# A change to a kernel

A Trainium2 kernel in raw Bass. Each change is traced through the code before it is run; then its result is given, and at the end why.

## The inputs

From the reference program:

~~~python
kernel_name = 'mk_recurrent_d1_jaxref_r8_dc89c3'
~~~

The reference program's inputs, by name, type and shape:

~~~text
L0_attn_x: float32 [8, 512, 128]
L0_attn_Wqkv: float32 [128, 384]
L0_attn_bqkv: float32 [384]
L0_attn_Wg: float32 [128, 341]
L0_attn_bg: float32 [341]
L0_attn_Wu: float32 [128, 341]
L0_attn_bu: float32 [341]
L0_attn_Wd: float32 [341, 128]
L0_attn_bd: float32 [128]
L0_attn_g1: float32 [128]
L0_attn_b1: float32 [128]
L0_attn_g2: float32 [128]
L0_attn_b2: float32 [128]
L0_ffn_cn_w1: float32 [128, 128]
L0_ffn_cn_b1: float32 [128]
L0_ffn_cn_w2: float32 [128, 64]
L0_ffn_cn_b2: float32 [64]
L0_ffn_cn_w3: float32 [64, 32]
L0_ffn_cn_b3: float32 [32]
L0_ffn_cn_w4: float32 [32, 1]
L0_ffn_cn_b4: float32 [1]
L0_ffn_gc_w1: float32 [128, 64]
L0_ffn_gc_b1: float32 [64]
L0_ffn_gc_w2: float32 [64, 32]
L0_ffn_gc_b2: float32 [32]
L0_ffn_gc_w3: float32 [32, 1]
L0_ffn_gc_b3: float32 [1]
L0_ffn_adaptive_range: float32 [1]
~~~

## The kernel

This version passes the check below. Parts that the changes do not touch are left out, as marked.

~~~python
from contextlib import ExitStack
import concourse.bass as bass
from concourse import mybir
F32 = mybir.dt.float32
F32R = mybir.dt.float32r
BF16 = mybir.dt.bfloat16
ALU = mybir.AluOpType
ACT = mybir.ActivationFunctionType
P = 128
BATCHES, SEQ, D = 8, 512, 128
TILES = SEQ // P
NTILE = BATCHES * TILES
HID = 2 * 512 // 3
CHUNKS = -(-HID // P)
CHUNK_ROWS = [min(P, HID - c * P) for c in range(CHUNKS)]
ACT_NORMS = 5
EARLY = 2
X1_SLOTS = {0: 5, 8: 6, 9: 7}
PAIRS = BATCHES // 2
CYCLES = 3
HALVES = ((0, 1), (2, 3))
SLOTS = CYCLES * PAIRS
LN_EPS, ATTN_EPS = 1e-5, 1e-6
BASE_COUPLING, W_GLOBAL, W_TOKEN = 0.1, 0.7, 0.3
BLK = D // 4
COLS = ["bq", "bk", "bv", "bd", "cn_b1", "cn_b2", "cn_b3", "cn_b4", "range", "gc_b1", "gc_b2", "gc_b3", "g1", "b1"] + \
    [f"bg{c}" for c in range(CHUNKS)] + [f"bu{c}" for c in range(CHUNKS)]
COL = {name: i for i, name in enumerate(COLS)}
SMALL = {"cn_w2": 64, "cn_w3": 64, "cn_w4": 4, "gc_w1": 64, "gc_w2": 32, "gc_w3": P, "eye": P}
SMALL_AT = {n: sum(list(SMALL.values())[:i]) for i, n in enumerate(SMALL)}
def gated_block(nc, x, w_first, w_small, w_ffn, w_down, cols, rows, out):
    x_dram = x.rearrange("b (p t) d -> b p (t d)", t=TILES)
    out_dram = out.rearrange("b (p t) d -> b p (t d)", t=TILES)
    with ExitStack() as ctx:
        def sb(name, shape, dt=F32):
            return ctx.enter_context(nc.sbuf_tensor(name, shape, dt))
        def sem(name):
            return ctx.enter_context(nc.semaphore(name))
        first_hi, first_lo = sb("first_hi", [P, 640], F32R), sb("first_lo", [P, 640], F32R)
        small = sb("small", [P, sum(SMALL.values())])
        ffn_hi, ffn_lo = sb("ffn_hi", [P, 2 * HID], F32R), sb("ffn_lo", [P, 2 * HID], F32R)
        wd = sb("wd", [P, CHUNKS, D])
        col = sb("col", [P, len(COLS)])
        row = sb("row", [P, 3 * D])
        bias3 = sb("bias3", [P, 384 + D], BF16)
        bias_col = sb("bias_col", [P, 4])
        bias_split = sb("bias_split", [P, 4, 4], BF16)
        eye_bf = sb("eye_bf", [P, P], BF16)
        ones_bf = sb("ones_bf", [P, SEQ], BF16)
        sign = sb("sign", [P, 1])
        minus_one = sb("minus_one", [P, 1])
        minus_half = sb("minus_half", [P, TILES])
        half_b4 = sb("half_b4", [P, 1])
        half_gb3 = sb("half_gb3", [P, 1])
        gain = sb("gain", [P, 2])
        bffn = sb("bffn", [P, 2 * CHUNKS])
        eye = small[:, SMALL_AT["eye"]:SMALL_AT["eye"] + P]
        def sm(name, rows_=P):
            return small[0:rows_, SMALL_AT[name]:SMALL_AT[name] + SMALL[name]]
# ... lines 60 to 63 left out
        pq = sb("pq", [P, NTILE, 2, D])
        r_tok = sb("r_tok", [P, NTILE, D])
        r_flat = r_tok[:, :, :].rearrange("p n d -> p (n d)")
        first_raw = r_flat[:, 0:640]
        ffn_raw = r_flat[:, 640:640 + 2 * HID]
        ffn_scaled = r_flat[:, 1344:1344 + 2 * HID]
        x1g = sb("x1g", [P, BATCHES, TILES, D])
        x1_hi, x1_lo = sb("x1_hi", [P, BATCHES, SEQ], F32R), sb("x1_lo", [P, BATCHES, SEQ], F32R)
        xT_hi, xT_lo = sb("xT_hi", [P, 2, SEQ], F32R), sb("xT_lo", [P, 2, SEQ], F32R)
        q_stage = sb("q_stage", [P, 2, 2, SEQ])
        eq, qf = q_stage[:, 0], q_stage[:, 1]
        h1 = q_stage
        ek, kf = sb("ek", [P, 3, D]), sb("kf", [P, 3, D])
        v1 = sb("v1", [P, 3, D + 1])
        kv_sb = sb("kv_sb", [P, 2, D + 1])
        u1, x1n = sb("u1", [P, 2, TILES, D]), sb("x1n", [P, 2, TILES, D])
        h2, h3 = sb("h2", [P, 2, SEQ]), sb("h3", [P, 2, SEQ // 2])
        pq_flat = pq[:, :, :, :].rearrange("p n a d -> p (n a d)")
        def in_pq(at, n):
            return pq_flat[:, at * SEQ:(at + n) * SEQ]
        hid = [in_pq(3 * i, 3).rearrange("p (c n) -> p c n", c=CHUNKS) for i in range(2)]
# ... lines 85 to 100 left out
        cpl = sb("cpl", [P, SLOTS, 2, TILES])
        ab = sb("ab", [P, PAIRS, 6, 2 * TILES])
        bank = [ctx.enter_context(nc.psum_tensor(f"bank{i}", [P, SEQ], F32)) for i in range(6)]
        bank67 = ctx.enter_context(nc.psum_tensor("bank67", [P, TILES, SEQ // 2], F32))
        ps_xT, ps_q, ps_k, ps_kv, ps_num = bank[0], bank[2], [bank[3], bank[4], bank[1]], bank[5], bank67
        ps_x1T = [bank[0][:], bank67[:, 2:4].rearrange("p a n -> p (a n)")]
        ps_h1, ps_h2 = [bank[3], bank[4]], [bank[1], bank[2]]
        ps_h3 = bank[5][:, 0:SEQ // 2]
        ps_bias = bank[1][:, 0:SEQ // 2].bitcast(BF16)
        ps_gf = bank[2][:, 0:3 * BATCHES].rearrange("p (a b) -> p a b", a=3)
        ps_bf = bank[5][:, 440:440 + 2 * CHUNKS]
        ps_z = bank67[:, 0, 0:SLOTS * 8].rearrange("p (s n) -> p s n", s=SLOTS)
        ps_gate = [bank[0][:], bank67[:, 2:4].rearrange("p a n -> p (a n)")]
        ps_up, ps_down = [bank[3], bank[4]], [bank[1], bank[2]]
        ps_last = [bank[2], bank67[:, 0], bank[0], bank[3]]
        ps_un = bank[5][:].rearrange("p (t d) -> p t d", t=TILES)
        ps_ax = bank67[:, 0:2].rearrange("p a n -> p (a n)").rearrange("p (t d) -> p t d", t=TILES)
        x_loaded = [sem(f"x_loaded{b}") for b in range(BATCHES)]
        first_loaded, small_loaded, ffn_loaded = sem("first_loaded"), sem("small_loaded"), sem("ffn_loaded")
        down_loaded, cols_loaded, rows_loaded = sem("down_loaded"), sem("cols_loaded"), sem("rows_loaded")
        sign_ready, first_hi_ready, centred = sem("sign_ready"), sem("first_hi_ready"), sem("centred")
        first_ready, bias_ready, ffn_ready, bffn_ps, bffn_ready = [
            sem(n) for n in ("first_ready", "bias_ready", "ffn_ready", "bffn_ps", "bffn_ready")]
        ffn_step, pool_const, cols_ready, consts_ready = sem("ffn_step"), sem("pool_const"), sem("cols_ready"), sem("consts_ready")
        eye_ready, split_ready, bias_ps, rstd0_ready = [
            sem(n) for n in ("eye_ready", "split_ready", "bias_ps", "rstd0_ready")]
        dve_step, pool_step = sem("dve_step"), sem("pool_step")
        st_ready, mv_ready, mean_ready = [[sem(f"{n}{i}") for i in range(3)] for n in ("st_ready", "mv_ready", "mean_ready")]
        rstd_ready = [None, sem("rstd_ready1"), sem("rstd_ready2")]
        xn_ready, tx_ready = sem("xn_ready"), sem("tx_ready")
        xT_ps, xT_hi_ready, xT_lo_ready = sem("xT_ps"), sem("xT_hi_ready"), sem("xT_lo_ready")
        q_ps, eq_ready, qf_ready = sem("q_ps"), sem("eq_ready"), sem("qf_ready")
        k_ps, ek_ready, kf_ready, v_ready, pq_ready = [sem(n) for n in ("k_ps", "ek_ready", "kf_ready", "v_ready", "pq_ready")]
# ... lines 134 to 139 left out
        r_ready, s_ready, cpl_ready, ab_ready, xa_ready, ax_ready, o_ready = [
            sem(n) for n in ("r_ready", "s_ready", "cpl_ready", "ab_ready", "xa_ready", "ax_ready", "o_ready")]
# ... lines 142 to 145 left out
        def gate_of(n):
            return bank[1] if n == 2 else ps_gate[n % 2]
        def up_of(n):
            return bank[2] if n == 2 else ps_up[n % 2]
        block = ctx.enter_context(nc.Block())
        @block.sync
        def _(sp):
            sp.dma_start(x_tok[:, 0], x_dram[0]).then_inc(x_loaded[0], 16)
            sp.dma_start(col[:], cols).then_inc(cols_loaded, 16)
            sp.dma_start(small[:], w_small).then_inc(small_loaded, 16)
            sp.dma_start(first_raw[:], w_first).then_inc(first_loaded, 16)
# ... lines 157 to 159 left out
            sp.dma_start(ffn_raw[:], w_ffn).then_inc(ffn_loaded, 16)
            sp.dma_start(wd[:], w_down).then_inc(down_loaded, 16)
            for b in range(3, BATCHES):
                sp.dma_start(x_tok[:, b], x_dram[b]).then_inc(x_loaded[b], 16)
# ... lines 164 to 174 left out
        def _(pool):
            steps = [0]
            def link(ins):
                steps[0] += 1
                ins.then_inc(pool_step, 1)
                pool.wait_ge(pool_step, steps[0])
            def power(i, b, tiles=range(TILES), half=0):
                pool.wait_ge(mean_ready[i], b + half + 1)
                ts = slice(tiles[0], tiles[-1] + 1)
                link(pool.tensor_scalar(ve[i][:, b, ts], mv[i][:, b, ts, 1], 1.0, LN_EPS, ALU.mult, ALU.add))
                return pool.tensor_tensor(rstd[i][:, b, ts], ve[i][:, b, ts], minus_half[:, ts], ALU.pow)
            def norm_x(b):
                link(power(0, b))
                for t in range(TILES):
                    last = pool.tensor_scalar(xn_tok[:, b, t], x_tok[:, b, t], nm[0][:, b, t:t + 1],
                                              rstd[0][:, b, t:t + 1], ALU.add, ALU.mult)
                last.then_inc(xn_ready, 1)
            def rstd_of(i, b):
                link(power(i, b))
                pool.tensor_tensor(nmr[i][:, b], nm[i][:, b], rstd[i][:, b], ALU.mult).then_inc(rstd_ready[i], 1)
            def finish(b):
                pool.wait_ge(un_ready, b + 1)
                pool.wait_ge(y_ready, b)
                pool.wait_ge(y_stored[b % 2], 16 * (b // 2))
                link(pool.tensor_tensor(yb[b % 2], un[b % 2], tx_tok[:, b], ALU.mult))
                pool.tensor_tensor(yb[b % 2], yb[b % 2], x_tok[:, b], ALU.add).then_inc(y_ready, 1)
            def norm_x1(b):
                pool.wait_ge(rstd_ready[1], b + 1)
                pool.wait_ge(x1n_ready, b)
                pool.wait_ge(x1T_ps, b - 1)
                pool.wait_ge(x1g_ready, b - 1)
                for t in range(TILES):
                    last = pool.tensor_scalar(x1n[:, b % 2, t], u1[:, b % 2, t], nm[1][:, b, t:t + 1],
                                              rstd[1][:, b, t:t + 1], ALU.add, ALU.mult)
                last.then_inc(x1n_ready, 1)
            def scale_x1(b):
                pool.wait_ge(x1n_ready, b + 1)
                if b == 0:
                    pool.wait_ge(rows_loaded, 16)
                pool.tensor_tensor(x1g[:, b], x1n[:, b % 2], row_g1.unsqueeze(1).to_broadcast([P, TILES, D]),
                                   ALU.mult).then_inc(x1g_ready, 1)
            def twist_x(b):
                pool.wait_ge(xn_ready, b + 1)
                for to, frm, s in ((0, 2, 1.0), (1, 3, -1.0), (2, 0, -1.0), (3, 1, 1.0)):
                    last = pool.tensor_scalar(tx_tok[:, b, :, to * BLK:(to + 1) * BLK],
                                              xn_tok[:, b, :, frm * BLK:(frm + 1) * BLK], s, 0.0, ALU.mult, ALU.add)
                last.then_inc(tx_ready, 1)
            def scalars_2(j):
                pool.wait_ge(cpl_ready, PAIRS + j + 1)
                c0, c1 = [cpl[:, j + PAIRS * n].rearrange("p a t -> p (a t)") for n in range(2)]
                a1, b1, t0 = [ab[:, j, i] for i in (0, 1, 4)]
                link(pool.tensor_tensor(t0, c0, c1, ALU.mult))
                pool.tensor_scalar(a1, t0, -1.0, 1.0, ALU.mult, ALU.add)
                link(pool.tensor_tensor(b1, c0, c1, ALU.add))
            def scalars_3(j):
                pool.wait_ge(cpl_ready, 2 * PAIRS + j + 1)
                c2 = cpl[:, j + 2 * PAIRS].rearrange("p a t -> p (a t)")
                a1, b1, a, b, t0, t1 = [ab[:, j, i] for i in range(6)]
                pool.tensor_tensor(t1, c2, b1, ALU.mult)
                link(pool.tensor_tensor(t0, c2, a1, ALU.mult))
                pool.tensor_tensor(a, a1, t1, ALU.subtract)
                pool.tensor_tensor(b, b1, t0, ALU.add).then_inc(ab_ready, 1)
            def gate_rows(b):
                pool.wait_ge(g_ready, b + 1)
                pool.tensor_tensor(tx_tok[:, b], xn_tok[:, b], row_g2.unsqueeze(1).to_broadcast([P, TILES, D]),
                                   ALU.mult)
                link(pool.tensor_tensor(xn_tok[:, b], xn_tok[:, b],
                                        row_b2.unsqueeze(1).to_broadcast([P, TILES, D]), ALU.mult))
                pool.tensor_tensor(x_tok[:, b], x_tok[:, b], xn_tok[:, b], ALU.add).then_inc(mn_ready, 1)
            pool.memset(minus_half[:], -0.5).then_inc(pool_const, 1)
            pool.wait_ge(pool_const, 1)
# ... lines 246 to 248 left out
            for b in range(BATCHES + 2):
# ... lines 250 to 255 left out
                if b - 2 >= ACT_NORMS:
                    norm_x1(b - 2)
                if 3 <= b < BATCHES + 1:
                    scale_x1(b - 3)
            for j in range(PAIRS):
                scalars_2(j)
            for j in range(PAIRS):
                scalars_3(j)
                if j < 2:
                    scale_x1(BATCHES - 2 + j)
            for b in range(BATCHES):
                gate_rows(b)
                if b == BATCHES - 1:
# ... lines 269 to 275 left out
        def _(act):
            def hi_x(b):
                act.wait_ge(xT_ps, b + 1)
                if b >= 2:
                    act.wait_ge(k_ps, TILES * (b - 1))
                act.activation(xT_hi[:, b % 2], ps_xT[:], ACT.Identity,
                               accum_out=sum_hi[:, b:b + 1]).then_inc(xT_hi_ready, 1)
            def exp_q(b):
                act.wait_ge(q_ps, b + 1)
                if b >= 2:
                    act.wait_ge(qf_ready, b - 1)
                act.activation(eq[:, b % 2], ps_q[:], ACT.Exp, bias=minus_one[:, 0:1]).then_inc(eq_ready, 1)
            def token_tile(n):
                act.wait_ge(k_ps, n + 1)
                if n >= 3:
                    act.wait_ge(kf_ready, n - 2)
                act.activation(ek[:, n % 3], ps_k[n % 3][:, 0:D], ACT.Exp, bias=minus_one[:, 0:1]).then_inc(ek_ready, 1)
                if n >= 3:
                    act.wait_ge(kv_ps, n - 2)
                act.copy(v1[:, n % 3, 0:D], ps_k[n % 3][:, D:2 * D]).then_inc(v_ready, 1)
                act.copy(pq[:, n].rearrange("p a d -> p (a d)"), ps_k[n % 3][:, 2 * D:4 * D]).then_inc(pq_ready, 1)
            def norm_1(b, tiles=range(TILES)):
                act.wait_ge(rstd_ready[1], b + 1)
                if b >= 2:
                    act.wait_ge(x1T_ps, b - 1)
                    act.wait_ge(x1g_ready, b - 1)
                for t in tiles:
                    last = act.activation(x1n[:, b % 2, t], u1[:, b % 2, t], ACT.Identity,
                                          scale=rstd[1][:, b, t:t + 1], bias=nmr[1][:, b, t:t + 1])
                if tiles[-1] == TILES - 1:
                    last.then_inc(x1n_ready, 1)
            def hi_x1(b):
                act.wait_ge(x1T_ps, b + 1)
                act.copy(x1_hi[:, b], ps_x1T[b // 7]).then_inc(x1_hi_ready, 1)
            def global_act(i):
                act.wait_ge(gf_ps, i + 1)
                if i == 2:
                    act.activation(gt[:], ps_gf[:, 2], ACT.Tanh, scale=0.5, bias=half_gb3[:, 0:1]).then_inc(gf_act, 1)
                else:
                    m, dst, name = ((64, gh1, "gc_b1"), (32, gh2, "gc_b2"))[i]
                    act.activation(dst[0:m], ps_gf[0:m, i], ACT.Gelu, scale=1.0 / SEQ if i == 0 else 1.0,
                                   bias=col[0:m, COL[name]:COL[name] + 1]).then_inc(gf_act, 1)
            def gelu_1(s, pars=(0, 1)):
                for par in pars:
                    m = 2 * s + par
                    act.wait_ge(h1_ps, m + 1)
                    if s >= 2:
                        act.wait_ge(h2_ps, s - 1)
                    act.activation(h1[:, s % 2, par], ps_h1[par][:], ACT.Gelu,
                                   scale=-1.0 if s >= 2 * PAIRS else 1.0, bias=col[:, COL["cn_b1"]:COL["cn_b1"] + 1]).then_inc(h1_ready, 1)
            def gelu_2(s):
                act.wait_ge(h2_ps, s + 1)
                if s >= 2:
                    act.wait_ge(h3_ps, s - 1)
                for ch in range(2):
                    cs = slice(ch * 256, (ch + 1) * 256)
                    act.activation(h2[:, s % 2, cs], ps_h2[s % 2][:, cs], ACT.Gelu,
                                   bias=col[:, COL["cn_b2"]:COL["cn_b2"] + 1]).then_inc(h2_ready, 1)
            def gelu_3(s):
                act.wait_ge(h3_ps, s + 1)
                if s >= 2:
                    act.wait_ge(z_ps, s - 1)
                act.activation(h3[:, s % 2], ps_h3, ACT.Gelu,
                               bias=col[:, COL["cn_b3"]:COL["cn_b3"] + 1]).then_inc(h3_ready, 1)
            def tanh_z(s):
                act.wait_ge(z_ps, s + 1)
                act.activation(tt[:, s].rearrange("p par (ch u) -> p u ch par", ch=2),
                               ps_z[:, s].rearrange("p (u ch par) -> p u ch par", u=2, ch=2), ACT.Tanh,
                               bias=half_b4[:, 0:1], scale=0.5).then_inc(tt_ready, 1)
            def scale_xn(b):
                act.wait_ge(ab_ready, b // 2 + 1)
                if b == EARLY:
                    act.wait_ge(tt_ready, SLOTS)
                else:
                    act.wait_ge(o_ready, b)
                for t in range(TILES):
                    i = TILES * (b % 2) + t
                    last = act.mul(ps_ax[:, t], xn_tok[:, b, t], ab[:, b // 2, 2, i:i + 1])
                last.then_inc(ax_ready, 1)
            def silu_o(b):
                act.wait_ge(o_ready, b + 1)
                act.activation(xn_tok[:, b], xn_tok[:, b], ACT.Silu).then_inc(g_ready, 1)
            def silu_gate(n):
                b, c = divmod(n, CHUNKS)
                act.wait_ge(gate_ps, n + 1)
                if n >= 2:
                    act.wait_ge(hid_ready, n - 1)
                if n == 0:
                    act.wait_ge(bffn_ready, 1)
                m = CHUNK_ROWS[c]
                act.activation(sg[n % 2][0:m], gate_of(n)[0:m], ACT.Silu,
                               bias=bffn[0:m, c:c + 1]).then_inc(sg_ready, 1)
            def norm_2(b):
                act.wait_ge(rstd_ready[2], b + 1)
                if b == BATCHES - 3:
                    act.wait_ge(y_ready, b - 1)
                elif b >= 1:
                    act.wait_ge(y_ready, b if b < BATCHES - 3 else b - 1)
                for t in range(TILES):
                    last = act.activation(un[b % 2][:, t] if b == BATCHES - 3 else ps_un[:, t], u2[b % 2][:, t],
                                          ACT.Identity, scale=rstd[2][:, b, t:t + 1], bias=nmr[2][:, b, t:t + 1])
                last.then_inc(un_ready, 1)
            act.wait_ge(small_loaded, 16)
            act.copy(eye_bf[:], eye).then_inc(eye_ready, 1)
            act.wait_ge(consts_ready, 1)
            act.wait_ge(sign_ready, 1)
# ... lines 382 to 432 left out
        def _(dve):
            steps = [0]
            def mark(ins):
                steps[0] += 1
                ins.then_inc(dve_step, 1)
                return ins
            def link(ins):
                mark(ins)
                dve.wait_ge(dve_step, steps[0])
            def measure(i, b, src, tiles=range(TILES)):
                for t in tiles:
                    last = dve.bn_stats(st[i][:, b, t], src[:, t])
                last.then_inc(st_ready[i], 1)
            def moments(i, b, tiles=range(TILES), half=0):
                dve.wait_ge(st_ready[i], b + half + 1)
                for t in tiles:
                    last = dve.bn_aggr(mv[i][:, b, t], st[i][:, b, t])
                last.then_inc(mv_ready[i], 1)
            def negate_mean(i, b, tiles=range(TILES), half=0):
                dve.wait_ge(mv_ready[i], b + half + 1)
                ts = slice(tiles[0], tiles[-1] + 1)
                dve.tensor_scalar(nm[i][:, b, ts], mv[i][:, b, ts, 0], -1.0, None, ALU.mult).then_inc(mean_ready[i], 1)
            def stats(i, b, src):
                measure(i, b, src)
                moments(i, b)
                negate_mean(i, b)
            def stats_x(b):
                dve.wait_ge(x_loaded[b], 16)
                stats(0, b, x_tok[:, b])
            def norm_first(b):
                dve.wait_ge(rstd0_ready, 1)
                for t in range(TILES):
                    last = dve.tensor_scalar(xn_tok[:, b, t], x_tok[:, b, t], nm[0][:, b, t:t + 1],
                                             rstd[0][:, b, t:t + 1], ALU.add, ALU.mult)
                last.then_inc(xn_ready, 1)
            def lo_x(b):
                dve.wait_ge(xT_hi_ready, b + 1)
                if b >= 2:
                    dve.wait_ge(k_ps, TILES * (b - 1))
                dve.scalar_tensor_tensor(out=xT_lo[:, b % 2], in0=ps_xT[:], scalar=1.0,
                                         in1=xT_hi[:, b % 2].bitcast(F32), op0=ALU.mult, op1=ALU.subtract,
                                         accum_out=sum_lo[:, b:b + 1]).then_inc(xT_lo_ready, 1)
            def feature_q(b):
                dve.wait_ge(eq_ready, b + 1)
                if b >= 2:
                    dve.wait_ge(num_ps, b - 1)
                dve.scalar_tensor_tensor(out=qf[:, b % 2], in0=eq[:, b % 2], scalar=1.0, in1=ps_q[:],
                                         op0=ALU.min, op1=ALU.max).then_inc(qf_ready, 1)
            def feature_k(n):
                dve.wait_ge(pq_ready, n + 1)
                if n >= 3:
                    dve.wait_ge(kv_ps, n - 2)
                dve.scalar_tensor_tensor(out=kf[:, n % 3], in0=ek[:, n % 3], scalar=1.0, in1=ps_k[n % 3][:, 0:D],
                                         op0=ALU.min, op1=ALU.max).then_inc(kf_ready, 1)
            def copy_kv(b):
                dve.wait_ge(kv_ps, TILES * (b + 1))
                if b >= 2:
                    dve.wait_ge(num_ps, b - 1)
                dve.tensor_copy(kv_sb[:, b % 2], ps_kv[:, 0:D + 1]).then_inc(kv_ready, 1)
            def add_eps(b):
                dve.wait_ge(num_ps, b + 1)
                dve.tensor_scalar(den[:, b], ps_num[:, :, D], ATTN_EPS, None, ALU.add).then_inc(den_ready, 1)
            def invert_den(b):
                dve.wait_ge(den_ready, b + 1)
                dve.reciprocal(rden[:, b], den[:, b]).then_inc(rden_ready, 1)
            def attend(b):
                dve.wait_ge(rden_ready, b + 1)
                if b >= 2:
                    dve.wait_ge(x1n_ready, b - 1)
                for t in range(TILES):
                    last = dve.scalar_tensor_tensor(out=u1[:, b % 2, t], in0=ps_num[:, t, 0:D],
                                                    scalar=rden[:, b, t:t + 1], in1=xn_tok[:, b, t],
                                                    op0=ALU.mult, op1=ALU.add)
                last.then_inc(u1_ready, 1)
            def measure_u1(b):
                dve.wait_ge(u1_ready, b + 1)
                measure(1, b, u1[:, b % 2])
            def stats_u1(b):
                measure_u1(b)
                moments(1, b)
                negate_mean(1, b)
            def lo_x1(b):
                dve.wait_ge(x1_hi_ready, b + 1)
                dve.tensor_tensor(x1_lo[:, b], ps_x1T[b // 7], x1_hi[:, b].bitcast(F32), ALU.subtract).then_inc(x1_lo_ready, 1)
            def coupling(s):
                j = s % PAIRS
                dve.wait_ge(tt_ready, s + 1)
                if s == 0:
                    dve.wait_ge(base_ready, 1)
                dve.scalar_tensor_tensor(out=cpl[:, s], in0=tt[:, s], scalar=gain[:, 1:2],
                                         in1=base[:, 2 * j:2 * j + 2].unsqueeze(2).to_broadcast([P, 2, TILES]),
                                         op0=ALU.mult, op1=ALU.add).then_inc(cpl_ready, 1)
            def next_r(s):
                cycle, j = divmod(s, PAIRS)
                dve.wait_ge(cpl_ready, s + 1)
                for i in range(2 * TILES):
# ... lines 529 to 538 left out
                    if i % TILES == TILES - 1:
                        ins.then_inc(r_ready, 1)
            def minus_s(b):
                j, par = divmod(b, 2)
                dve.wait_ge(r_ready, b + 1)
                for t in range(TILES):
                    n = TILES * b + t
                    last = dve.scalar_tensor_tensor(out=pq[:, n, 1], in0=pq[:, n, 0], scalar=cpl[:, j, par, t:t + 1],
                                                    in1=pq[:, n, 1], op0=ALU.mult, op1=ALU.subtract)
                last.then_inc(s_ready, 1)
# ... lines 549 to 562 left out
            def o3(b):
                j = b // 2
                dve.wait_ge(ax_ready, b - EARLY + 1)
                for t in range(TILES):
                    i = TILES * (b % 2) + t
                    last = dve.scalar_tensor_tensor(out=xn_tok[:, b, t], in0=tx_tok[:, b, t],
                                                    scalar=ab[:, j, 3, i:i + 1], in1=ps_ax[:, t],
                                                    op0=ALU.mult, op1=ALU.add)
                last.then_inc(o_ready, 1)
            def hidden(n):
                b, c = divmod(n, CHUNKS)
                m = CHUNK_ROWS[c]
                dve.wait_ge(up_ps, n + 1)
                dve.wait_ge(sg_ready, n + 1)
                if b >= 2:
                    dve.wait_ge(down_ps, b - 1)
                dve.scalar_tensor_tensor(out=hid[b % 2][0:m, c], in0=up_of(n)[0:m],
                                         scalar=bffn[0:m, CHUNKS + c:CHUNKS + c + 1], in1=sg[n % 2][0:m],
                                         op0=ALU.add, op1=ALU.mult).then_inc(hid_ready, 1)
            def residual_2(b):
                dve.wait_ge(down_ps, b + 1)
                dve.wait_ge(x1g_ready, b + 1)
                if b >= 2:
                    dve.wait_ge(un_ready, b - 1)
                dve.tensor_tensor(u2[b % 2], ps_down[b % 2][:].rearrange("p (t d) -> p t d", t=TILES), x1g[:, b],
                                  ALU.add).then_inc(u2_ready, 1)
                dve.wait_ge(u2_ready, b + 1)
                stats(2, b, u2[b % 2])
            def residual_last(half):
                b = BATCHES - 1
                dve.wait_ge(down_ps, BATCHES + half)
                if half == 0:
                    dve.wait_ge(x1g_ready, BATCHES)
                    dve.wait_ge(un_ready, b - 1)
                for t in HALVES[half]:
                    last = dve.tensor_tensor(u2[b % 2][:, t], ps_last[t][:, 0:D], x1g[:, b, t], ALU.add)
                last.then_inc(u2_ready, 1)
            def measure_last(half):
                dve.wait_ge(u2_ready, BATCHES + half)
                measure(2, BATCHES - 1, u2[(BATCHES - 1) % 2], HALVES[half])
            def finish(b):
                dve.wait_ge(un_ready, b + 1)
                dve.wait_ge(mn_ready, b + 1)
                if b >= 2:
                    dve.wait_ge(y_stored[b % 2], 16 * (b // 2))
                link(dve.tensor_tensor(ps_un, ps_un, tx_tok[:, b], ALU.mult))
                if b == BATCHES - 2:
                    dve.wait_ge(y_ready, b)
                dve.tensor_tensor(yb[b % 2], ps_un, x_tok[:, b], ALU.add).then_inc(y_ready, 1)
            def centre_last(half):
                b = BATCHES - 1
                dve.wait_ge(mean_ready[2], BATCHES + half)
                if half == 0:
                    dve.wait_ge(mn_ready, BATCHES)
                for t in HALVES[half]:
                    last = dve.scalar_tensor_tensor(out=u2[b % 2][:, t], in0=u2[b % 2][:, t],
                                                    scalar=nm[2][:, b, t:t + 1], in1=tx_tok[:, b, t],
                                                    op0=ALU.add, op1=ALU.mult)
                last.then_inc(centred, 1)
            def finish_last(half):
                b = BATCHES - 1
                dve.wait_ge(centred, half + 1)
                dve.wait_ge(rstd_ready[2], BATCHES + half)
                for t in HALVES[half]:
                    last = dve.scalar_tensor_tensor(out=u2[b % 2][:, t], in0=u2[b % 2][:, t],
                                                    scalar=rstd[2][:, b, t:t + 1], in1=x_tok[:, b, t],
                                                    op0=ALU.mult, op1=ALU.add)
                last.then_inc(y_ready, 1)
            def split_bias():
                dve.wait_ge(cols_loaded, 16)
                dve.tensor_scalar(bias_col[:, 0:2], col[:, 0:2], 1.0, None, ALU.add)
                dve.tensor_copy(bias_col[:, 2:3], col[:, 2:3])
                link(dve.tensor_tensor(bias_col[:, 3:4], col[:, 3:4], col[:, COL["b1"]:COL["b1"] + 1], ALU.add))
                for part in range(3):
                    last = dve.tensor_copy(bias_split[:, :, part], bias_col[:])
                    if part < 2:
                        link(last)
                        link(dve.tensor_tensor(bias_col[:], bias_col[:], bias_split[:, :, part], ALU.subtract))
                last.then_inc(split_ready, 1)
            dve.memset(minus_one[:], -1.0)
            dve.memset(bias3[:], 0.0)
            dve.memset(ones_bf[:], 1.0)
            dve.memset(v1[:, :, D:D + 1], 1.0)
            for i, s in enumerate((-1.0, 1.0, 1.0, -1.0)):
                last = dve.memset(sign[BLK * i:BLK * (i + 1)], s)
            last.then_inc(consts_ready, 1)
            dve.wait_ge(consts_ready, 1)
            stats_x(0)
            split_bias()
            dve.wait_ge(first_loaded, 16)
# ... lines 653 to 655 left out
            dve.wait_ge(bias_ps, 1)
            dve.tensor_copy(bias3[0:3], ps_bias[0:3]).then_inc(bias_ready, 1)
            dve.wait_ge(x_loaded[1], 16)
            measure(0, 1, x_tok[:, 1])
            dve.wait_ge(first_hi_ready, 1)
            dve.tensor_tensor(first_lo[:], first_raw[:], first_hi[:].bitcast(F32), ALU.subtract).then_inc(first_ready, 1)
            moments(0, 1)
            negate_mean(0, 1)
            lo_x(0)
            dve.tensor_scalar(half_b4[:], col[:, COL["cn_b4"]:COL["cn_b4"] + 1], 0.5, None, ALU.mult)
            dve.tensor_scalar(half_gb3[:], col[:, COL["gc_b3"]:COL["gc_b3"] + 1], 0.5, None, ALU.mult)
            dve.tensor_scalar(gain[:, 0:1], col[:, COL["range"]:COL["range"] + 1], W_GLOBAL, None, ALU.mult)
            dve.tensor_scalar(gain[:, 1:2], col[:, COL["range"]:COL["range"] + 1], W_TOKEN, None,
                              ALU.mult).then_inc(cols_ready, 1)
            stats_x(2)
            for b in range(BATCHES):
# ... lines 672 to 677 left out
                if b == BATCHES - 1:
                    dve.wait_ge(xT_lo_ready, BATCHES)
                    dve.tensor_tensor(ctx_sum[:], sum_hi[:], sum_lo[:], ALU.add).then_inc(ctx_ready, 1)
                if b >= 1:
                    copy_kv(b - 1)
# ... lines 683 to 697 left out
                    measure(0, b + 3, x_tok[:, b + 3])
                if 3 <= b < BATCHES - 1:
                    lo_x1(b - 3)
                if b + 3 < BATCHES:
                    moments(0, b + 3)
                    negate_mean(0, b + 3)
                if b == 1:
                    dve.wait_ge(ffn_loaded, 16)
                    dve.tensor_scalar(ffn_scaled[:], ffn_raw[:], col[:, COL["g1"]:COL["g1"] + 1], None,
                                      ALU.mult).then_inc(ffn_step, 1)
                if b == 5:
                    dve.wait_ge(ffn_step, 1)
                    dve.tensor_copy(ffn_hi[:], ffn_scaled[:]).then_inc(ffn_step, 1)
# ... lines 711 to 730 left out
            dve.wait_ge(gf_act, 3)
            dve.tensor_scalar(base[:], gt[:], gain[:, 0:1], BASE_COUPLING, ALU.mult, ALU.add).then_inc(base_ready, 1)
            for s in range(SLOTS):
                coupling(s)
# ... lines 735 to 770 left out
        def _(pe):
            def transposes(dst, src):
                for t in range(TILES):
                    last = pe.transpose(dst[:, t * P:(t + 1) * P], src[:, t], eye)
                return last
            def transpose_x(b):
                pe.wait_ge(xn_ready, b + 1)
                if b >= 1:
                    pe.wait_ge(xT_lo_ready, b)
                if b >= 5:
                    pe.wait_ge(x1_lo_ready, b - 4)
                transposes(ps_xT, xn_tok[:, b]).then_inc(xT_ps, 1)
            def project_q(b):
# ... lines 784 to 794 left out
                pe.wait_ge(xT_lo_ready, b + 1)
                pe.matmul(ps_q[:], first_hi[:, wq], lo, start=False, stop=True).then_inc(q_ps, 1)
            def project_tokens(n):
                b, t = divmod(n, TILES)
                if n >= 3:
                    pe.wait_ge(kf_ready, n - 2)
                dst = ps_k[n % 3]
                hi, lo = xT_hi[:, b % 2, t * P:(t + 1) * P], xT_lo[:, b % 2, t * P:(t + 1) * P]
                pe.matmul(dst[:], hi, first_hi[:, 0:4 * D], start=True, stop=False)
                pe.matmul(dst[:], hi, first_lo[:, 0:4 * D], start=False, stop=False)
                pe.matmul(dst[:, 0:2 * D], ones_bf[:, 0:P], bias3[:, D:3 * D], start=False, stop=False)
                pe.matmul(dst[:], lo, first_hi[:, 0:4 * D], start=False, stop=True).then_inc(k_ps, 1)
            def sum_kv(n):
                b, t = divmod(n, TILES)
                pe.wait_ge(kf_ready, n + 1)
                pe.wait_ge(v_ready, n + 1)
                if t == 0 and b >= 1:
                    pe.wait_ge(kv_ready, b)
                pe.matmul(ps_kv[:, 0:D + 1], kf[:, n % 3], v1[:, n % 3], start=(t == 0),
                          stop=(t == TILES - 1)).then_inc(kv_ps, 1)
            def numerator(b):
                pe.wait_ge(kv_ready, b + 1)
                pe.wait_ge(qf_ready, b + 1)
                if b >= 1:
                    pe.wait_ge(u1_ready, b)
                for t in range(TILES):
                    last = pe.matmul(ps_num[:, t, 0:D + 1], qf[:, b % 2, t * P:(t + 1) * P], kv_sb[:, b % 2],
                                     start=True, stop=True)
                last.then_inc(num_ps, 1)
            def transpose_x1(b):
                pe.wait_ge(x1n_ready, b + 1)
                if 1 <= b < BATCHES - 1:
                    pe.wait_ge(x1_lo_ready, b)
                pe.wait_ge(xT_lo_ready, min(b + 5, BATCHES))
                transposes(ps_x1T[b // 7], x1n[:, b % 2]).then_inc(x1T_ps, 1)
            def layer_1(s, pars=(0, 1)):
                cycle, j = divmod(s, PAIRS)
                for par in pars:
                    m = 2 * s + par
                    if cycle >= 1:
                        pe.wait_ge(r_ready, m - 2 * PAIRS + 1)
                    if m >= 2:
                        pe.wait_ge(h1_ready, m - 1)
                    n0 = 2 * TILES * j + TILES * par
                    src = pq[:, n0:n0 + TILES, 0] if cycle == 0 else r_tok[:, n0:n0 + TILES]
                    transposes(ps_h1[par], src).then_inc(h1_ps, 1)
            def layer_2(s):
                pe.wait_ge(h1_ready, 2 * s + 2)
                if s >= 2:
                    pe.wait_ge(h2_ready, 2 * (s - 1))
                for par in range(2):
                    last = pe.matmul(ps_h2[s % 2][64 * par:64 * par + 64, :], sm("cn_w2"), h1[:, s % 2, par],
                                     start=True, stop=True)
                last.then_inc(h2_ps, 1)
            def layer_3(s):
                if s == 0:
                    pe.wait_ge(bffn_ready, 1)
                else:
                    pe.wait_ge(h3_ready, s)
                for ch in range(2):
                    pe.wait_ge(h2_ready, 2 * s + ch + 1)
                    last = pe.matmul(ps_h3[64 * ch:64 * ch + 64, :], sm("cn_w3"),
                                     h2[:, s % 2, ch * 256:(ch + 1) * 256], start=True, stop=True)
                last.then_inc(h3_ps, 1)
            def layer_4(s):
                pe.wait_ge(h3_ready, s + 1)
                if s == 0:
                    pe.wait_ge(u1_ready, BATCHES)
                else:
                    pe.wait_ge(tt_ready, s)
                for u in range(2):
                    last = pe.matmul(ps_z[:, s, 4 * u:4 * u + 4], h3[:, s % 2, u * P:(u + 1) * P], sm("cn_w4"),
                                     start=True, stop=True)
                last.then_inc(z_ps, 1)
            def global_layer(i):
                if i == 0:
                    pe.wait_ge(ctx_ready, 1)
                    pe.matmul(ps_gf[0:64, 0], sm("gc_w1"), ctx_sum[:], start=True, stop=True).then_inc(gf_ps, 1)
                else:
                    pe.wait_ge(gf_act, i)
                    k, m, src, w = ((64, 32, gh1, "gc_w2"), (32, P, gh2, "gc_w3"))[i - 1]
                    pe.matmul(ps_gf[0:m, i], sm(w, k), src[0:k], start=True, stop=True).then_inc(gf_ps, 1)
            def ffn_bias():
                pe.wait_ge(ffn_loaded, 16)
                pe.wait_ge(cols_loaded, 16)
                pe.wait_ge(kv_ready, BATCHES)
                for i in range(2 * CHUNKS):
                    k, c = divmod(i, CHUNKS)
                    m = CHUNK_ROWS[c]
                    last = pe.matmul(ps_bf[0:m, i:i + 1], ffn_raw[:, k * HID + c * P:k * HID + c * P + m],
                                     col[:, COL["b1"]:COL["b1"] + 1], start=True, stop=True)
                last.then_inc(bffn_ps, 1)
            def gate_up(n, parts=(0, 1)):
                b, c = divmod(n, CHUNKS)
                m = CHUNK_ROWS[c]
                free = {2: 0, 4: 1}.get(n, n - 1)
                if free > 0 and 0 in parts:
                    pe.wait_ge(sg_ready, free)
                for k in parts:
                    dst, done = ((gate_of(n), gate_ps), (up_of(n), up_ps))[k]
                    if k == 1 and free > 0:
                        pe.wait_ge(hid_ready, free)
                    w = slice(k * HID + c * P, k * HID + c * P + m)
                    pe.matmul(dst[0:m], ffn_hi[:, w], x1_hi[:, b], start=True, stop=False)
                    pe.matmul(dst[0:m], ffn_hi[:, w], x1_lo[:, b], start=False, stop=False)
                    pe.matmul(dst[0:m], ffn_lo[:, w], x1_hi[:, b], start=False, stop=True).then_inc(done, 1)
            def down(b, tiles):
                pe.wait_ge(hid_ready, CHUNKS * (b + 1))
                if b >= 2:
                    pe.wait_ge(u2_ready, b - 1)
                dst = ps_down[b % 2]
                for t in tiles:
                    pe.matmul(dst[:, t * P:(t + 1) * P], ones_bf[:, 0:P], bias3[:, 3 * D:4 * D], start=True, stop=False)
                    for c, m in enumerate(CHUNK_ROWS):
                        last = pe.matmul(dst[:, t * P:(t + 1) * P], hid[b % 2][0:m, c, t * P:(t + 1) * P],
                                         wd[0:m, c], start=False, stop=(c == CHUNKS - 1))
                if tiles[-1] == TILES - 1:
                    last.then_inc(down_ps, 1)
            def down_last():
                b = BATCHES - 1
                for t in range(TILES):
                    if t == 0:
                        pe.wait_ge(u2_ready, b - 1)
                    if t == 1:
                        pe.wait_ge(o_ready, BATCHES)
                    if t == 2:
                        pe.wait_ge(hid_ready, CHUNKS * (b + 1) - 1)
                    pe.matmul(ps_last[t][:, 0:D], ones_bf[:, 0:P], bias3[:, 3 * D:4 * D], start=True, stop=False)
                    for c in range(CHUNKS - 1):
                        pe.wait_ge(hid_ready, CHUNKS * b + c + 1)
                        m = CHUNK_ROWS[c]
                        pe.matmul(ps_last[t][:, 0:D], hid[b % 2][0:m, c, t * P:(t + 1) * P], wd[0:m, c],
                                  start=False, stop=False)
                pe.wait_ge(hid_ready, CHUNKS * (b + 1))
                c = CHUNKS - 1
                m = CHUNK_ROWS[c]
                for tiles in HALVES:
                    for t in tiles:
                        last = pe.matmul(ps_last[t][:, 0:D], hid[b % 2][0:m, c, t * P:(t + 1) * P], wd[0:m, c],
                                         start=False, stop=True)
                    last.then_inc(down_ps, 1)
            pe.wait_ge(small_loaded, 16)
            pe.wait_ge(eye_ready, 1)
            pe.wait_ge(split_ready, 1)
            for i in range(4):
                last = pe.transpose(ps_bias[0:3, i * D:(i + 1) * D], bias_split[:, i, 0:3], eye_bf[:])
            last.then_inc(bias_ps, 1)
            transpose_x(0)
            for b in range(BATCHES):
                project_q(b)
                for t in range(TILES):
                    n = TILES * b + t
                    project_tokens(n)
                    if n >= 2:
                        sum_kv(n - 2)
                    if t == 1 and b + 1 < BATCHES:
                        transpose_x(b + 1)
                    if t == 3 and b >= 1:
                        numerator(b - 1)
                    if t == 3 and b >= 3:
                        transpose_x1(b - 3)
            sum_kv(NTILE - 2)
            sum_kv(NTILE - 1)
            pe.wait_ge(qf_ready, BATCHES)
# ... lines 959 to 991 left out
            gate_up(2)
            pe.wait_ge(down_loaded, 16)
            for b in range(1, BATCHES):
                for c in range(CHUNKS):
# ... lines 996 to 999 left out
def kernel(**inputs):
# ... lines 1001 to 1007 left out
    def padded(v, rows, at=0):
        out = np.zeros((rows,) + v.shape[1:], f32)
        out[at:at + v.shape[0]] = v
        return out
# ... lines 1012 to 1024 left out
    cols = [w["cn_b1"], np.tile(w["cn_b2"], 2), np.tile(w["cn_b3"], 4), np.repeat(w["cn_b4"], P),
# ... lines 1026 to 1035 left out
    for name, v in sent.items():
        v = np.ascontiguousarray(v)
        arrays[f"in_{name}"] = v
        args.append(nc.dram_tensor(f"in_{name}", v.shape, mybir.dt.from_np(v.dtype), kind="ExternalInput").ap())
    out = nc.dram_tensor("out", sent["x"].shape, F32, kind="ExternalOutput").ap()
# ... lines 1041 to 1044 left out
~~~

## The check

Each version is built for the chip and then run in the instruction-level simulator with its race detector on. The run must end, and the outputs must be finite and agree with the reference within bounds. A version can fail by a data race, a semaphore race, a deadlock, NaN or inf, wrong values, a read of memory that it has not written, or a refusal by the build. The simulator fills memory that was never written with NaN and refuses most reads of bytes that still belong to an earlier tile. The race detector takes semaphore waits and drains, with what follows from them, as order. Queue order serves between TensorE's matmuls and transposes, except in the row-tile case below; on another engine it does not order a compute instruction's write after an earlier compute instruction's read, whatever the distance. It also counts as data races, when nothing orders them, two engines on one PSUM bank and 32-partition quadrant, reads included; two matmuls from different row tiles of one tiling mode into one bank and quadrant; and two Pool instructions in which different Q7 cores both read or both write the same 16 partitions, the cores being counted from each operand's start partition. A wait on an engine's compute instruction covers its earlier compute instructions. Most reads of SBUF or PSUM bytes last written under another tensor's name are refused, padding included.

## Change 1, to the kernel above

~~~diff
--- before.py
+++ after.py
@@ -14,6 +14,7 @@
 CHUNKS = -(-HID // P)
 CHUNK_ROWS = [min(P, HID - c * P) for c in range(CHUNKS)]
 ACT_NORMS = 5
+DOWN_ROWS = CHUNK_ROWS[:-1] + [CHUNK_ROWS[-1] + 2]
 EARLY = 2
 X1_SLOTS = {0: 5, 8: 6, 9: 7}
 PAIRS = BATCHES // 2
@@ -42,9 +43,9 @@
         wd = sb("wd", [P, CHUNKS, D])
         col = sb("col", [P, len(COLS)])
         row = sb("row", [P, 3 * D])
-        bias3 = sb("bias3", [P, 384 + D], BF16)
-        bias_col = sb("bias_col", [P, 4])
-        bias_split = sb("bias_split", [P, 4, 4], BF16)
+        bias3 = sb("bias3", [P, 384], BF16)
+        bias_col = sb("bias_col", [P, 3])
+        bias_split = sb("bias_split", [P, 3, 4], BF16)
         eye_bf = sb("eye_bf", [P, P], BF16)
         ones_bf = sb("ones_bf", [P, SEQ], BF16)
         sign = sb("sign", [P, 1])
@@ -67,6 +68,7 @@
         first_raw = r_flat[:, 0:640]
         ffn_raw = r_flat[:, 640:640 + 2 * HID]
         ffn_scaled = r_flat[:, 1344:1344 + 2 * HID]
+        mix = r_flat[:, 2048:2048 + P]
         x1g = sb("x1g", [P, BATCHES, TILES, D])
         x1_hi, x1_lo = sb("x1_hi", [P, BATCHES, SEQ], F32R), sb("x1_lo", [P, BATCHES, SEQ], F32R)
         xT_hi, xT_lo = sb("xT_hi", [P, 2, SEQ], F32R), sb("xT_lo", [P, 2, SEQ], F32R)
@@ -106,7 +108,8 @@
         ps_x1T = [bank[0][:], bank67[:, 2:4].rearrange("p a n -> p (a n)")]
         ps_h1, ps_h2 = [bank[3], bank[4]], [bank[1], bank[2]]
         ps_h3 = bank[5][:, 0:SEQ // 2]
-        ps_bias = bank[1][:, 0:SEQ // 2].bitcast(BF16)
+        ps_bias = bank[1][:, 0:3 * D // 2].bitcast(BF16)
+        ps_wd = bank67[:, 2, 0:D]
         ps_gf = bank[2][:, 0:3 * BATCHES].rearrange("p (a b) -> p a b", a=3)
         ps_bf = bank[5][:, 440:440 + 2 * CHUNKS]
         ps_z = bank67[:, 0, 0:SLOTS * 8].rearrange("p (s n) -> p s n", s=SLOTS)
@@ -118,6 +121,8 @@
         x_loaded = [sem(f"x_loaded{b}") for b in range(BATCHES)]
         first_loaded, small_loaded, ffn_loaded = sem("first_loaded"), sem("small_loaded"), sem("ffn_loaded")
         down_loaded, cols_loaded, rows_loaded = sem("down_loaded"), sem("cols_loaded"), sem("rows_loaded")
+        mix_zero, mix_ready, mix_ps, wd_ready, hid_ones = [
+            sem(n) for n in ("mix_zero", "mix_ready", "mix_ps", "wd_ready", "hid_ones")]
         sign_ready, first_hi_ready, centred = sem("sign_ready"), sem("first_hi_ready"), sem("centred")
         first_ready, bias_ready, ffn_ready, bffn_ps, bffn_ready = [
             sem(n) for n in ("first_ready", "bias_ready", "ffn_ready", "bffn_ps", "bffn_ready")]
@@ -259,6 +264,9 @@
                     scale_x1(b - 3)
             for j in range(PAIRS):
                 scalars_2(j)
+            pool.wait_ge(r_ready, 2 * (PAIRS + 2))
+            for i in range(2):
+                pool.memset(hid[i][64:P, CHUNKS - 1], 1.0).then_inc(hid_ones, 1)
             for j in range(PAIRS):
                 scalars_3(j)
                 if j < 2:
@@ -576,6 +584,8 @@
                 dve.wait_ge(sg_ready, n + 1)
                 if b >= 2:
                     dve.wait_ge(down_ps, b - 1)
+                elif c == CHUNKS - 1:
+                    dve.wait_ge(hid_ones, b + 1)
                 dve.scalar_tensor_tensor(out=hid[b % 2][0:m, c], in0=up_of(n)[0:m],
                                          scalar=bffn[0:m, CHUNKS + c:CHUNKS + c + 1], in1=sg[n % 2][0:m],
                                          op0=ALU.add, op1=ALU.mult).then_inc(hid_ready, 1)
@@ -628,11 +638,20 @@
                                                     scalar=rstd[2][:, b, t:t + 1], in1=x_tok[:, b, t],
                                                     op0=ALU.mult, op1=ALU.add)
                 last.then_inc(y_ready, 1)
+            def bias_rows():
+                dve.wait_ge(mix_zero, 1)
+                for i, name in enumerate(("bd", "b1")):
+                    last = dve.tensor_copy(mix[:, CHUNK_ROWS[-1] + i:CHUNK_ROWS[-1] + i + 1],
+                                           col[:, COL[name]:COL[name] + 1])
+                last.then_inc(mix_ready, 1)
+            def add_rows():
+                dve.wait_ge(mix_ps, 1)
+                dve.wait_ge(down_loaded, 16)
+                dve.tensor_tensor(wd[:, CHUNKS - 1], wd[:, CHUNKS - 1], ps_wd, ALU.add).then_inc(wd_ready, 1)
             def split_bias():
                 dve.wait_ge(cols_loaded, 16)
                 dve.tensor_scalar(bias_col[:, 0:2], col[:, 0:2], 1.0, None, ALU.add)
-                dve.tensor_copy(bias_col[:, 2:3], col[:, 2:3])
-                link(dve.tensor_tensor(bias_col[:, 3:4], col[:, 3:4], col[:, COL["b1"]:COL["b1"] + 1], ALU.add))
+                link(dve.tensor_copy(bias_col[:, 2:3], col[:, 2:3]))
                 for part in range(3):
                     last = dve.tensor_copy(bias_split[:, :, part], bias_col[:])
                     if part < 2:
@@ -643,6 +662,7 @@
             dve.memset(bias3[:], 0.0)
             dve.memset(ones_bf[:], 1.0)
             dve.memset(v1[:, :, D:D + 1], 1.0)
+            dve.memset(mix, 0.0).then_inc(mix_zero, 1)
             for i, s in enumerate((-1.0, 1.0, 1.0, -1.0)):
                 last = dve.memset(sign[BLK * i:BLK * (i + 1)], s)
             last.then_inc(consts_ready, 1)
@@ -662,6 +682,7 @@
             moments(0, 1)
             negate_mean(0, 1)
             lo_x(0)
+            bias_rows()
             dve.tensor_scalar(half_b4[:], col[:, COL["cn_b4"]:COL["cn_b4"] + 1], 0.5, None, ALU.mult)
             dve.tensor_scalar(half_gb3[:], col[:, COL["gc_b3"]:COL["gc_b3"] + 1], 0.5, None, ALU.mult)
             dve.tensor_scalar(gain[:, 0:1], col[:, COL["range"]:COL["range"] + 1], W_GLOBAL, None, ALU.mult)
@@ -701,6 +722,8 @@
                 if b + 3 < BATCHES:
                     moments(0, b + 3)
                     negate_mean(0, b + 3)
+                if b == 0:
+                    add_rows()
                 if b == 1:
                     dve.wait_ge(ffn_loaded, 16)
                     dve.tensor_scalar(ffn_scaled[:], ffn_raw[:], col[:, COL["g1"]:COL["g1"] + 1], None,
@@ -817,6 +840,8 @@
                 pe.wait_ge(qf_ready, b + 1)
                 if b >= 1:
                     pe.wait_ge(u1_ready, b)
+                else:
+                    pe.wait_ge(wd_ready, 1)
                 for t in range(TILES):
                     last = pe.matmul(ps_num[:, t, 0:D + 1], qf[:, b % 2, t * P:(t + 1) * P], kv_sb[:, b % 2],
                                      start=True, stop=True)
@@ -884,6 +909,9 @@
                     last = pe.matmul(ps_bf[0:m, i:i + 1], ffn_raw[:, k * HID + c * P:k * HID + c * P + m],
                                      col[:, COL["b1"]:COL["b1"] + 1], start=True, stop=True)
                 last.then_inc(bffn_ps, 1)
+            def turn_rows():
+                pe.wait_ge(mix_ready, 1)
+                pe.matmul(ps_wd, mix, eye, start=True, stop=True).then_inc(mix_ps, 1)
             def gate_up(n, parts=(0, 1)):
                 b, c = divmod(n, CHUNKS)
                 m = CHUNK_ROWS[c]
@@ -904,10 +932,9 @@
                     pe.wait_ge(u2_ready, b - 1)
                 dst = ps_down[b % 2]
                 for t in tiles:
-                    pe.matmul(dst[:, t * P:(t + 1) * P], ones_bf[:, 0:P], bias3[:, 3 * D:4 * D], start=True, stop=False)
-                    for c, m in enumerate(CHUNK_ROWS):
+                    for c, m in enumerate(DOWN_ROWS):
                         last = pe.matmul(dst[:, t * P:(t + 1) * P], hid[b % 2][0:m, c, t * P:(t + 1) * P],
-                                         wd[0:m, c], start=False, stop=(c == CHUNKS - 1))
+                                         wd[0:m, c], start=(c == 0), stop=(c == CHUNKS - 1))
                 if tiles[-1] == TILES - 1:
                     last.then_inc(down_ps, 1)
             def down_last():
@@ -919,15 +946,14 @@
                         pe.wait_ge(o_ready, BATCHES)
                     if t == 2:
                         pe.wait_ge(hid_ready, CHUNKS * (b + 1) - 1)
-                    pe.matmul(ps_last[t][:, 0:D], ones_bf[:, 0:P], bias3[:, 3 * D:4 * D], start=True, stop=False)
                     for c in range(CHUNKS - 1):
                         pe.wait_ge(hid_ready, CHUNKS * b + c + 1)
-                        m = CHUNK_ROWS[c]
+                        m = DOWN_ROWS[c]
                         pe.matmul(ps_last[t][:, 0:D], hid[b % 2][0:m, c, t * P:(t + 1) * P], wd[0:m, c],
-                                  start=False, stop=False)
+                                  start=(c == 0), stop=False)
                 pe.wait_ge(hid_ready, CHUNKS * (b + 1))
                 c = CHUNKS - 1
-                m = CHUNK_ROWS[c]
+                m = DOWN_ROWS[c]
                 for tiles in HALVES:
                     for t in tiles:
                         last = pe.matmul(ps_last[t][:, 0:D], hid[b % 2][0:m, c, t * P:(t + 1) * P], wd[0:m, c],
@@ -936,7 +962,7 @@
             pe.wait_ge(small_loaded, 16)
             pe.wait_ge(eye_ready, 1)
             pe.wait_ge(split_ready, 1)
-            for i in range(4):
+            for i in range(3):
                 last = pe.transpose(ps_bias[0:3, i * D:(i + 1) * D], bias_split[:, i, 0:3], eye_bf[:])
             last.then_inc(bias_ps, 1)
             transpose_x(0)
@@ -949,6 +975,8 @@
                         sum_kv(n - 2)
                     if t == 1 and b + 1 < BATCHES:
                         transpose_x(b + 1)
+                    if n == TILES - 1:
+                        turn_rows()
                     if t == 3 and b >= 1:
                         numerator(b - 1)
                     if t == 3 and b >= 3:
~~~

### Trace

1. The hunks in order.
- `DOWN_ROWS`: HID = 341, CHUNKS = 3, CHUNK_ROWS = [128, 128, 85], so DOWN_ROWS = [128, 128, 87].
- `bias3`, `bias_col`, `bias_split` lose the fourth bias.
- `mix` = `r_flat[:, 2048:2176]`, which is `r_tok` tile 16.
- `ps_bias` shrinks to 384 bf16; `ps_wd` = `bank67[:, 2, 0:128]`.
- Five new semaphores.
- Pool: wait `r_ready >= 12`, two memsets of `hid[i][64:128, 2]` to 1.0, `hid_ones`.
- `hidden`: for b < 2, c = 2, waits `hid_ones >= b + 1`.
- New `bias_rows`, `add_rows`; `split_bias` drops the bd + b1 column.
- `mix` memset; calls of `bias_rows` and `add_rows`.
- `numerator(0)` waits `wd_ready`; `turn_rows` at n = 3.
- `down`, `down_last`: bias matmul removed, `start=(c == 0)`, rows from DOWN_ROWS.
- Three bias transposes in place of four.

2. Shrunk bias. `bias_col[:, 0:2]` and `[:, 2:3]` cover all three columns; the `link` now on the copy covers the earlier `tensor_scalar`. Transposes i = 0..2 write bf16 columns 0..384 of `ps_bias`, and `tensor_copy(bias3[0:3], ps_bias[0:3])` has 384 on both sides. `bias3[:, D:3 * D]` ends at 384. `project_q` is partly left out.

3. `mix`. `ffn_scaled` ends at 1344 + 682 = 2026, below 2048. The memset increments `mix_zero`; `bias_rows` waits on it and writes columns 85 and 86 from `col`, loaded before the `cols_loaded` wait in `split_bias`. `turn_rows` waits `mix_ready`. Can `next_r` overwrite tile 16 before the matmul reads it? DVE passes `mix_ps >= 1` in `add_rows`, earlier in its stream, so no.

4. `ps_wd` and `wd`. `bank67` holds 4 × 256 fp32, so index 2 starts at column 512, the second bank. `matmul(ps_wd, mix, eye)` gives out[m, n] = mix[n, m]: row 85 is bd, row 86 is b1, the other rows are zero, all 128 partitions written. The first other user of that bank is `numerator(0)`, which waits `wd_ready`, incremented by the add that reads `ps_wd`. `add_rows` has one SBUF input and one PSUM input, and waits `down_loaded`. The host packing of `w_down` is left out. The later reads of `wd` by `down` follow the same `wd_ready` wait on PE.

5. A cycle through `add_rows`? DVE waits `mix_ps` at the end of trip b = 0. PE reaches `turn_rows` after `project_tokens(3)`, which waits `kf_ready >= 1`, after `sum_kv(1)`, which waits `kf_ready >= 2`, and after `transpose_x(1)`, which waits `xT_lo_ready >= 1`. The `feature_k` calls stand in left-out lines before `add_rows` in the trip; the printed lines show no cycle.

6. `down` arithmetic. Rows 85 and 86 of chunk 2 hold 1.0 and meet the rows bd and b1 of `wd`, the sum the removed matmul added. `hidden` writes only `[0:m]` with m = 85, so the ones survive for b >= 2. In `down`, each tile's group finishes before the next `start=True` in the bank. In `down_last` the four open groups sit in `bank[2]`, the first bank of `bank67`, `bank[0]` and `bank[3]`, all different. The waits at t = 0, 1, 2 stay in front of the first matmul, so none went with the removed lines.

7. Which bytes do the memsets hit? `hid[i] = in_pq(3 * i, 3)`, and SEQ = 512 floats is two tiles of `pq` (256 floats each). `hid[0][:, 2]` is floats 1024..1536, tiles n = 4, 5, both halves a = 0, 1. `hid[1][:, 2]` is floats 2560..3072, tiles n = 10, 11. These belong to batch 1 (pair j = 0) and batch 2 (pair j = 1). Partitions 64..127 start on a quadrant and lie in SBUF, legal for Pool.

8. Who still uses those tiles?
- `layer_1` reads `pq[:, n0:n0 + TILES, 0]` only in cycle 0.
- `minus_s(b)` reads `pq[:, n, 0]` and rewrites `pq[:, n, 1]`, after `r_ready >= b + 1`.
- `next_r` is partly left out. It increments `r_ready` at i = 3 and i = 7, twice per s.
Running the count: s = 0..3 gives 1..8, s = 4 gives 9, 10, s = 5 gives 11, 12. `layer_1` agrees: for s = 9, par = 1, m = 19 and the wait is 19 − 8 + 1 = 12, so 12 is the end of `next_r(5)`, cycle 1 of pair 1. Cycle 2 has no later `layer_1` to feed: the largest wait is m = 23, giving 16, the end of `next_r(7)`. So 12 covers cycle 1 for pairs 0 and 1, the two pairs holding tiles 4, 5, 10, 11.

9. Does 12 also cover `minus_s(1)` and `minus_s(2)`? A wait on an engine's compute instruction covers its earlier compute instructions. The call order is left out, as is the use of `s_ready`. `minus_s(b)` uses the cycle-0 coupling `cpl[:, j]` and waits only on the cycle-0 count b + 1; its result in `pq[:, n, 1]` has no printed reader. The printed lines thus tie it to cycle 0 and show no access to these tiles after increment 12. The PE reads in cycle 0 precede `coupling(4)` through `h1_ps`, `z_ps`, `tt_ready`, and `next_r(5)` waits `cpl_ready >= 6`.

10. Pool neighbours. Before: `scalars_2(3)`, ending in a `link`, which also covers its unlinked `a1` write, then the `r_ready` wait. The two memsets write partitions 64..127 from the same start partition, at different columns. After them comes `scalars_3(0)`: it waits `cpl_ready >= 9` only, then `tensor_tensor(t1, c2, b1)` writes `ab` on partitions 0..127. The check counts cores from each operand's start partition. For the memset, start 64, cores 0..3 write partitions 64..79, 80..95, 96..111, 112..127. For the `t1` write, start 0, cores 4..7 write those same partitions. Different cores write the same 16 partitions in two Pool instructions.

11. Is the memset ordered before that write? Pool never waits on `hid_ones`. `cpl_ready >= 9` comes from `coupling(8)`, which waits `tt_ready >= 9`; that chain runs through `layer_1(8)` and `r_ready`, not through `hid_ones`. The only waits on `hid_ones` are in `hidden(2)` and `hidden(5)`, defined for the feed-forward phase, and `coupling` carries no wait on `hid_ready`. No drain stands between. The Trainium skill, GPSIMD Engine Reference, warns that consecutive Pool instructions are no barrier between cores: a core starts the next instruction once its own share is done. So the second memset, and the first too, are unordered against the `t1` and `t0` writes. The rule as the check states it is about partitions, not bytes, so the different tensors `pq` and `ab` do not close it. The first Pool wait covering the memsets is the `link` after the `t0` write, too late.

12. Remaining: `hidden(2)` overwrites rows 64..84 after `hid_ones >= 1`, `hidden(5)` after 2; Pool increments come in that order. `down` reads rows 85, 86 after `hid_ready`, which follows those waits. The Pool wait on 12 needs `cpl_ready >= 6`, with no printed Pool dependency.

13. Weighing. The bias folding, banks, counts and the reuse of `pq` close on printed lines. The one open place is step 11: a Pool write starting at partition 64, next to full-width Pool writes starting at 0, with no wait between, on every schedule. The forecast is a data race between the memsets of `hid[i][64:P, 2]` and the first writes of `scalars_3(0)`.

Verdict before the run: it fails with a data race (chance of passing: 30 in 100).

### Result

The version failed with a data race.

~~~text
RaceCondition: Serialization hazard (Pool instruction with Q7 core 0 writing SBUF partitions 64-79 then Pool instruction with Q7 core 4 writing SBUF partitions 64-79): the earlier instruction is Pool instruction #138 and engine Pool is only synchronized with Pool instructions through #136 when the current instruction issues; two Q7 cores both reading, or both writing, the same 16 SBUF partitions at the same time can corrupt data and hang the Pool engine (seen on trn2 hardware). Make the Pool engine wait for the earlier instruction's completion before it issues the current one.
Earlier instruction:
I-309 :  PL Memset out=[dt.float32@pq_set+526848:[[8192, 64], [1, 512]]] mode=Const constant=1065353216  update:S[hid_ones]++1
Current instruction:
I-311 :  PL TensorTensor wait:S[cpl_ready]>=9 out=[dt.float32@ab_set+40:[[192, 128], [1, 8]]] in=[dt.float32@cpl_set+64:[[96, 128], [1, 8]], dt.float32@ab_set+8:[[192, 128], [1, 8]]] op=AluOpType.mult 
~~~

## Trying a fix

Steps 10 and 11 found this: Pool #138 is the `hid[1]` memset, core 0 on partitions 64-79; the `t1` write of `scalars_3(0)` puts core 4 there, with Pool synchronized only through #136. Pool must wait for `hid_ones` at 2, which covers both memsets, before `scalars_3(0)`.

~~~diff
--- before.py
+++ after.py
@@ -268,4 +268,5 @@
             for i in range(2):
                 pool.memset(hid[i][64:P, CHUNKS - 1], 1.0).then_inc(hid_ones, 1)
+            pool.wait_ge(hid_ones, 2)
             for j in range(PAIRS):
                 scalars_3(j)
~~~

The two memsets raise `hid_ones` to 2 and nothing else touches it, so the wait ends and orders both before the first `scalars_3(0)` write. It needs no other engine, so it adds no cycle. The closing `link` of `scalars_2(3)` covers the Pool writes in front. The risk left is a fault the first one hid: left-out readers of the `pq` tiles after `r_ready` 12, or the host packing of `wd`. Chance of passing: 88 in 100.

The patched version passed the check.

The run confirms that the added wait removes the race and that the simulator meets no second fault; the patched version was not run on a chip. The patch cures the fault with a real completion wait and keeps the whole change. The forecast's "nothing else touches it" is too wide: `hidden` also waits on `hid_ones`, though nothing else raises it.

## Why change 1 failed

The deciding rule comes from the check and the message: Q7 cores are counted from each operand's start partition, and two Pool instructions in which different cores write the same 16 partitions need a wait or an explicit drain between them, whatever the bytes. Before the change, `scalars_3` followed the closing `link` of `scalars_2`, and both start at partition 0. The message reports corruption and hangs seen on trn2 hardware.

The trace in hindsight. The forecast was right, and steps 10 and 11 decided it; both hold.

Step 13 overstates: the bias folding and the reuse of `pq` do not close on printed lines, as steps 4, 8 and 9 had themselves noted.

Steps 4 and 6 rested on the left-out packing of `w_down` (rows 85 and 86 of the last chunk being zero), step 5 on unseen `feature_k` calls, steps 8, 9 and 12 on the unseen body of `next_r` and call order of `minus_s`. The patched version, with one added wait, passes, which settles these doubts for the simulator. The trace named no second fault.

To carry over. When a change adds a Pool instruction, count the cores from each operand's own start partition. Where another Pool instruction has a different core read, or a different core write, the same 16 partitions that this one reads or writes respectively, check that a wait or a drain orders the first instruction's completion before the second issues, even when the tensors differ.
